# A change to a kernel

A Trainium2 kernel in raw Bass. Each change is traced through the code before it is run; then its result is given, and at the end why.

## The inputs

From the reference program:

~~~python
kernel_name = 'mk_macaron_d1_jaxref_r8_44e826'
~~~

The reference program's inputs, by name, type and shape:

~~~text
L0_attn_x: float32 [1, 2048, 128]
L0_attn_Wq: float32 [128, 128]
L0_attn_bq: float32 [128]
L0_attn_Wk: float32 [128, 128]
L0_attn_bk: float32 [128]
L0_attn_Wv: float32 [128, 128]
L0_attn_bv: float32 [128]
L0_attn_Wo: float32 [128, 128]
L0_attn_bo: float32 [128]
L0_ffn_ln1_w: float32 [128]
L0_ffn_ln2_w: float32 [128]
L0_ffn_wq: float32 [128, 128]
L0_ffn_wk: float32 [128, 64]
L0_ffn_wv: float32 [128, 64]
L0_ffn_wo: float32 [128, 128]
L0_ffn_router_w: float32 [128, 8]
L0_ffn_w_gate: float32 [8, 128, 448]
L0_ffn_w_up: float32 [8, 128, 448]
L0_ffn_w_down: float32 [8, 448, 128]
~~~

## The kernel

This version passes the check below. Parts that the changes do not touch are left out, as marked.

~~~python
import numpy as np
import concourse.bass as bass
from concourse import mybir
F32 = mybir.dt.float32
BF16 = mybir.dt.bfloat16
ALU = mybir.AluOpType
ACT = mybir.ActivationFunctionType
AX = mybir.AxisListType
T, D = 2048, 128
TT = T // 128
H, HD = 16, 8
HPG = 4
NG = H // HPG
CH = 512
NC = T // CH
TPC = CH // 128
KROWS = 96
GUARD = 9 * HD
E, M = 8, 448
MC, MR = 4, 112
NLAYER = 3
SCALE = float(1.0 / np.sqrt(np.float32(HD)))
MASKED = -1e30
LN_EPS, RMS_EPS = 1e-5, 1e-6
W_Q, W_QR, W_K, W_KR, W_V = range(5)
V_LN1, V_BV, V_BO, V_LN2 = range(4)
def core_schedule():
    chunks = []
    for g in range(NG):
        cs = list(range(NC))
        chunks += [(g, c) for c in (cs if g % 2 == 0 else cs[::-1])]
    maxima, due = [], []
    for j, (g, c) in enumerate(chunks):
# ... lines 34 to 41 left out
    total = len(steps)
# ... lines 43 to 96 left out
def macaron_kernel(nc, x_in, w5, b4, vecs, wo_w, rope, router, w_gate, w_up, w_down, out):
    def sb(name, shape, dt=F32):
        return nc.alloc_sbuf_tensor(name, shape, dt)
    xs = sb("xs", [128, TT, D])
    x1 = sb("x1", [128, TT, D])
    hT = sb("hT", [128, T])
# ... lines 103 to 108 left out
    arena = sb("arena", [128, 11 * CH])
    hn = onat
    def tmp(n):
        return arena[:, n * CH:(n + 1) * CH]
# ... lines 113 to 116 left out
    vbc = sb("vbc", [128, 4, D])
    oT = arena[:, 0:T]
    wos = sb("wos", [128, D])
    rts = sb("rts", [128, E])
    wgs = sb("wgs", [128, E, M])
    wus = sb("wus", [128, E, M])
    wds = sb("wds", [128, E, MC, D])
    identf = sb("identf", [128, 128])
    identb = sb("identb", [128, 128], BF16)
    mask_rows = sb("mask_rows", [128, 128], BF16)
    mask_cols = sb("mask_cols", [128, 128], BF16)
    revi = sb("revi", [128, E], mybir.dt.int32)
    rev = sb("rev", [128, E])
    stats = sb("stats", [128, TT, 6])
    mv = sb("mv", [128, TT, 2])
    rst = sb("rst", [128, 4, TT])
# ... lines 133 to 137 left out
    gw = rec[:, :, :].rearrange("p a (b t e) -> p (a b) t e", t=TT, e=E)
    gs = sb("gs", [128, 6, TT])
    ps = nc.alloc_psum_tensor("ps", [128, 8, CH], F32)
    pflat = probs[:, :, :, :].rearrange("p a h t -> p (a h t)")
    sgb = [pflat[:, i * CH:i * CH + M] for i in (0, 1)]
    acb = [pflat[:, i * CH:i * CH + M] for i in (2, 3)]
    atb = [pflat[0:MR, i * CH:(i + 1) * CH].rearrange("p (c t) -> p c t", c=MC) for i in (4, 5)]
    split = nc.dram_tensor("split", [2, 3, 128, T], BF16, kind="Internal").ap()
    guard = nc.dram_tensor("guard", [2, 3, 16, 128], BF16, kind="Internal").ap()
    sems = []
    def sem(name):
        s = nc.alloc_semaphore(name)
        sems.append(s)
        return s
    load_s = sem("load_s")
    const_s = sem("const_s")
    dve_s = sem("dve_s")
    pool_s = sem("pool_s")
# ... lines 156 to 194 left out
    h2_s = sem("h2_s")
    h2p_s = sem("h2p_s")
    h2t_s = sem("h2t_s")
    lg_s = sem("lg_s")
    mxl_s = sem("mxl_s")
    ex_s = sem("ex_s")
    gu_s = sem("gu_s")
    sg_s = sem("sg_s")
    ac_s = sem("ac_s")
    tp_s = sem("tp_s")
    at_s = sem("at_s")
    dn_s = sem("dn_s")
    acc_s = sem("acc_s")
    all_sems = range(min(s.num for s in sems), max(s.num for s in sems) + 1)
    assert len(all_sems) == len(sems)
    chunks, events = core_schedule()
    def group_end(g):
        return 2 * sum(TPC * (c + 1) for gg, c in chunks if gg <= g)
    pbuf = arena[:, 8 * CH:11 * CH].bitcast(BF16).rearrange("p (b l t) -> p b l t", b=2, l=3)
    def parts(i):
        return pbuf[:, i % 2, :, :]
    with nc.Block() as block:
        @block.sync
        def _(sp):
            sp.dma_start(xs[:, :, :], x_in.rearrange("(t p) d -> p t d", p=128)).then_inc(load_s, 16)
            sp.dma_start(rts[:, :], router).then_inc(load_s, 16)
            sp.dma_start(wgs[:, :, :], w_gate.rearrange("e d m -> d e m")).then_inc(load_s, 16)
            sp.dma_start(wus[:, :, :], w_up.rearrange("e d m -> d e m")).then_inc(load_s, 16)
            sp.dma_start(wds[0:MR, :, :, :], w_down.rearrange("e (c p) d -> p e c d", p=MR)).then_inc(load_s, 16)
            sp.wait_ge(load_s, 80)
        @block.gpsimd
        def _(pool):
            n = 0
            for tile, value in ((identf, 0.0), (identb, 0.0), (mask_rows, 0.0), (mask_cols, 0.0)):
                pool.memset(tile[:, :], value).then_inc(pool_s, 1)
                n += 1
            pool.iota(revi[:, :], pattern=[[-1, E]], base=E, channel_multiplier=0).then_inc(pool_s, 1)
            pool.wait_ge(pool_s, n + 1)
            for tile in (identf, identb):
                pool.affine_select(out=tile[:, :], in_=tile[:, :], compare_op=ALU.not_equal, fill=1.0,
                                   base=0, pattern=[[-1, 128]], channel_multiplier=1).then_inc(const_s, 1)
            pool.affine_select(out=mask_rows[:, :], in_=mask_rows[:, :], compare_op=ALU.is_ge, fill=MASKED,
                               base=0, pattern=[[-1, 128]], channel_multiplier=1).then_inc(const_s, 1)
            pool.affine_select(out=mask_cols[:, :], in_=mask_cols[:, :], compare_op=ALU.is_ge, fill=MASKED,
                               base=0, pattern=[[1, 128]], channel_multiplier=-1).then_inc(const_s, 1)
            pool.tensor_copy(rev[:, :], revi[:, :]).then_inc(const_s, 1)
            pool.wait_ge(const_s, 5)
        @block.vector
        def _(dve):
            dve.memset(vv[:, :, :, :], 1.0).then_inc(dve_s, 1)
            dve.memset(ka[64:96, :, :, :], 1.0).then_inc(dve_s, 1)
            dve.wait_ge(dve_s, 2)
    nc.all_engine_barrier(sems_to_clear=all_sems)
    with nc.Fori(0, NLAYER) as layer:
        with nc.Block() as block:
            @block.sync
            def _(sp):
                one = bass.ds(layer, 1)
                sp.dma_start(w5s[:, :, :], w5[one].rearrange("o p w d -> (o p) w d")).then_inc(par_s, 16)
                sp.dma_start(b4s[:, :], b4[one].rearrange("o p w -> (o p) w")).then_inc(par_s, 16)
                sp.dma_start(vbc[:, :, :].rearrange("p v d -> p (v d)"),
                             vecs[one].broadcast_to([128, 4 * D])).then_inc(par_s, 16)
                sp.dma_start(wos[:, :], wo_w[one].rearrange("o p d -> (o p) d")).then_inc(par_s, 16)
                sp.dma_start(rtab, rope[one].rearrange("o p a t -> (o p) a t")).then_inc(par_s, 16)
                for i in range(2 * NC):
                    c, which = i // 2, i % 2
                    sp.wait_ge(y2_s, i + 1)
                    sp.dma_start(split[which, :, :, c * CH:(c + 1) * CH].rearrange("l p t -> p l t"),
                                 parts(i)).then_inc(st_s[i % 2], 16)
                for k in (0, 1):
                    sp.wait_ge(st_s[k], 16 * NC)
            @block.vector
            def _(dve):
                n = [0]
                def link(ins):
                    n[0] += 1
                    ins.then_inc(dve_s, 1)
                    dve.wait_ge(dve_s, n[0])
# ... lines 273 to 277 left out
                link(ins)
                dve.tensor_scalar(rst[:, 0, :], mv[:, :, 1], LN_EPS, None, ALU.add).then_inc(var_s, 1)
                dve.wait_ge(std_s, 1)
                link(dve.reciprocal(rst[:, 1, :], rst[:, 0, :]))
# ... lines 282 to 288 left out
                link(ins)
                dve.tensor_scalar(rst[:, 2, :], rst[:, 2, :], 1.0 / D, RMS_EPS, ALU.mult, ALU.add).then_inc(var_s, 1)
                dve.wait_ge(std_s, 2)
                link(dve.reciprocal(rst[:, 3, :], rst[:, 2, :]))
                with dve.If(layer == 1):
                    dve.memset(rst[:, 0, :], 1.0).then_inc(dve_s, 1)
                with dve.If(layer != 1):
                    dve.tensor_copy(rst[:, 0, :], rst[:, 3, :]).then_inc(dve_s, 1)
                n[0] += 1
                dve.wait_ge(dve_s, n[0])
                dve.wait_ge(par_s, 80)
                for t in range(TT):
                    dve.scalar_tensor_tensor(hn[:, t, :], x1[:, t, :], rst[:, 0, t:t + 1], vbc[:, V_LN1, :],
                                             ALU.mult, ALU.mult).then_inc(hn_s, 1)
                def remainder(i):
                    dve.wait_ge(y0_s, i + 1)
                    dve.tensor_tensor(tmp(6 + i % 2), tmp(4 + i % 2), parts(i)[:, 0, :], ALU.subtract).then_inc(r_s, 1)
                for c in range(NC):
                    cols = slice(c * CH, (c + 1) * CH)
# ... lines 308 to 328 left out
            def _(pool):
                def third(i):
                    pool.wait_ge(y1_s, i + 1)
                    pool.tensor_tensor(parts(i)[:, 2, :], tmp(6 + i % 2), parts(i)[:, 1, :],
                                       ALU.subtract).then_inc(y2_s, 1)
                for i in range(2 * NC):
                    pool.wait_ge(rope_s, 2 * i + 2)
                    if i >= 2:
                        pool.wait_ge(r_s, i - 1)
                    pool.tensor_tensor(tmp(4 + i % 2), tmp(2 * (i % 2)), tmp(2 * (i % 2) + 1),
                                       ALU.add).then_inc(y_s, 1)
                    if i:
                        third(i - 1)
                third(2 * NC - 1)
            @block.scalar
            def _(act):
                act.wait_ge(var_s, 1)
                act.activation(rst[:, 0, :], rst[:, 0, :], ACT.Sqrt).then_inc(std_s, 1)
                act.wait_ge(var_s, 2)
                act.activation(rst[:, 2, :], rst[:, 2, :], ACT.Sqrt).then_inc(std_s, 1)
                def second(i):
                    act.wait_ge(r_s, i + 1)
                    act.activation(parts(i)[:, 1, :], tmp(6 + i % 2), ACT.Copy).then_inc(y1_s, 1)
                for c in range(NC):
                    act.wait_ge(htp_s, c + 1)
                    act.activation(hT[:, c * CH:(c + 1) * CH], ps[:, c % 2, :], ACT.Copy).then_inc(ht_s, 1)
                    for i in (2 * c, 2 * c + 1):
                        act.wait_ge(y_s, i + 1)
                        if i >= 2:
                            act.wait_ge(st_s[i % 2], 16 * (i // 2))
                        act.activation(parts(i)[:, 0, :], tmp(4 + i % 2), ACT.Copy).then_inc(y0_s, 1)
                        if i:
                            second(i - 1)
                second(2 * NC - 1)
            @block.tensor
            def _(pe):
                for c in range(NC):
                    for k in range(TPC):
                        t = TPC * c + k
                        pe.wait_ge(hn_s, t + 1)
                        if c >= 2:
                            pe.wait_ge(ht_s, c - 1)
                        ins = pe.transpose(ps[:, c % 2, k * 128:(k + 1) * 128], hn[:, t, :], identf[:, :])
                    ins.then_inc(htp_s, 1)
                    pe.wait_ge(ht_s, c + 1)
                    pe.wait_ge(par_s, 80)
                    for w in range(4):
                        if c:
                            pe.wait_ge(rope_s, 4 * (c - 1) + w + 1)
                        pe.matmul(ps[:, 2 + w, :], w5s[:, w, :], hT[:, c * CH:(c + 1) * CH],
                                  start=True, stop=True).then_inc(proj_s, 1)
                    if c >= 2:
                        pe.wait_ge(vv_s, c - 1)
                    for k in range(TPC):
                        t = TPC * c + k
                        ins = pe.matmul(ps[:, 6 + c % 2, k * 128:(k + 1) * 128], hT[:, t * 128:(t + 1) * 128],
                                        w5s[:, W_V, :], start=True, stop=True)
                    ins.then_inc(vp_s, 1)
        with nc.Block() as block:
            @block.sync
            def _(sp):
                def load(g):
                    b = g % 2
                    sp.wait_ge(zero_s, g + 1)
                    if g >= 2:
                        sp.wait_ge(scores_s, group_end(g - 2))
                    for s in range(9):
                        for which, level, dst in ((0, s % 3, qa), (1, s // 3, ka)):
                            src = split[which, level, g * HPG * HD:(g + 1) * HPG * HD, :]
                            sp.dma_start(dst[s * HD:(s + 1) * HD, b, :, :],
                                         src.rearrange("(h i) t -> i h t", i=HD)).then_inc(ld_s[g], 16)
                load(0)
                load(1)
                for ev in events:
                    if ev[0] == "maxout":
                        j = ev[1]
                        g, c = chunks[j]
                        sp.wait_ge(m3_s, j + 1)
                        if j >= 2:
                            sp.wait_ge(mrow_s[j % 2], 16 * (j // 2))
                        sp.dma_start(guard[j % 2].rearrange("l r t -> r l t"), m3[:, j % 2, :, :]).then_inc(gd_s[j % 2], 16)
                        sp.wait_ge(gd_s[j % 2], 16 * (j // 2 + 1))
                        sp.dma_start(qa[GUARD:GUARD + 3, g % 2, :, c * CH:(c + 1) * CH],
                                     guard[j % 2].rearrange("l (h q) t -> l h (q t)", h=HPG)).then_inc(mrow_s[j % 2], 16)
                    elif ev[0] == "reload" and ev[1] + 2 < NG:
                        load(ev[1] + 2)
            @block.tensor
            def _(pe):
                mi = 0
                pe.wait_ge(ot0_s, 1)
                for ev in events:
                    kind = ev[0]
                    if kind in ("rowmax", "maxout", "normalise"):
# ... lines 422 to 440 left out
                    elif kind == "maxout":
                        j = ev[1]
                        pe.wait_ge(mx_s, j + 1)
                        pe.transpose(ps[0:16, bank, 0:128], mx[:, j % 2, :], identf[:, :]).then_inc(mm_s, 1)
                    elif kind == "normalise":
                        j = ev[1]
# ... lines 447 to 486 left out
            def _(act):
                for ev in events:
                    if ev[0] == "scores":
                        _, s, j, kt, pair = ev
                        g, c = chunks[j]
                        n = CH - max(0, kt - TPC * c) * 128
                        u = 2 * s + pair
                        if s >= 2 and pair == 0:
                            act.wait_ge(pv_s, s - 1)
                        act.wait_ge(scores_s, u + 1)
                        act.activation(probs[:, s % 2, 2 * pair:2 * pair + 2, 0:n],
                                       ps[:, 2 * (u % 2):2 * (u % 2) + 2, 0:n], ACT.Exp,
                                       scale=SCALE).then_inc(exp_s, 1)
                    elif ev[0] == "evacuate":
                        j = ev[1]
                        act.wait_ge(pv_s, sum(TPC * (c + 1) for _, c in chunks[:j + 1]))
                        if j >= 2:
                            act.wait_ge(otn_s, j - 1)
                        act.activation(otf[:, j % 2, :], ps[:, 6 + j % 2, :], ACT.Copy).then_inc(otf_s, 1)
            @block.vector
            def _(dve):
                dve.memset(ps[:, 6:8, :], 0.0).then_inc(ot0_s, 1)
                mi = 0
                n = [0]
                def link(ins):
                    n[0] += 1
                    ins.then_inc(dvb_s, 1)
                    dve.wait_ge(dvb_s, n[0])
                for ev in events:
                    kind = ev[0]
                    if kind in ("rowmax", "maxout", "normalise"):
                        bank = 4 + mi % 2
                        mi += 1
                        dve.wait_ge(mm_s, mi)
                    if kind == "rowmax":
                        _, j, qt, h, kc = ev
                        g, c = chunks[j]
                        w = min(CH, (TPC * c + qt + 1) * 128 - kc * CH)
                        dve.tensor_reduce(mpart[:, j % 2, 4 * h + qt, kc:kc + 1], ps[:, bank, 0:w],
                                          axis=AX.X, op=ALU.max).then_inc(mfree_s, 1)
                        if qt == TPC - 1 and h == HPG - 1 and kc == c:
                            dve.wait_ge(mfree_s, mi)
                            if j >= 2:
                                dve.wait_ge(m3_s, j - 1)
                            dve.tensor_reduce(mx[:, j % 2, :], mpart[:, j % 2, :, 0:c + 1], axis=AX.X,
                                              op=ALU.max, negate=True).then_inc(mx_s, 1)
                    elif kind == "maxout":
                        j = ev[1]
                        if j >= 2:
                            dve.wait_ge(mrow_s[j % 2], 16 * (j // 2))
                        src = ps[0:16, bank, 0:128]
                        link(dve.tensor_copy(m3[:, j % 2, 0, :], src))
                        dve.tensor_tensor(mr[:, 0, :], src, m3[:, j % 2, 0, :], ALU.subtract).then_inc(mfree_s, 1)
                        dve.wait_ge(mfree_s, mi)
                        link(dve.tensor_copy(m3[:, j % 2, 1, :], mr[:, 0, :]))
                        dve.tensor_tensor(m3[:, j % 2, 2, :], mr[:, 0, :], m3[:, j % 2, 1, :],
                                          ALU.subtract).then_inc(m3_s, 1)
                    elif kind == "normalise":
                        j = ev[1]
                        g, c = chunks[j]
                        turned = ps[:, bank, :].rearrange("p (q h r) -> p q h r", q=TPC, r=32)
                        link(dve.reciprocal(rden[:, :, :, :], turned[:, :, :, HD:HD + 1]))
                        dve.tensor_tensor(
                            onat[:, TPC * c:TPC * (c + 1), 32 * g:32 * g + 32].rearrange("p q (h i) -> p q h i", i=HD),
                            turned[:, :, :, 0:HD], rden[:, :, :, :].broadcast_to([128, TPC, HPG, HD]),
                            ALU.mult).then_inc(mfree_s, 1)
                        dve.wait_ge(mfree_s, mi)
                        dve.engine_nop().then_inc(otn_s, 1)
            @block.gpsimd
            def _(pool):
                zeros = lambda b: qa[64:96, b, :, :].rearrange("p h t -> p (h t)").bitcast(F32)
                pool.memset(zeros(0), 0.0).then_inc(zero_s, 1)
                pool.memset(zeros(1), 0.0).then_inc(zero_s, 1)
                pool.wait_ge(zero_s, 2)
                for ev in events:
                    if ev[0] == "reload" and ev[1] + 2 < NG:
                        pool.wait_ge(scores_s, group_end(ev[1]))
                        pool.memset(zeros(ev[1] % 2), 0.0).then_inc(zero_s, 1)
                        pool.wait_ge(zero_s, ev[1] + 3)
        with nc.Block() as block:
            @block.tensor
            def _(pe):
                def project(c):
                    pe.wait_ge(ot_s, c + 1)
                    if c >= 2:
                        pe.wait_ge(x2_s, c - 1)
                    for k in range(TPC):
                        t = TPC * c + k
                        ins = pe.matmul(ps[:, 2 + c % 2, k * 128:(k + 1) * 128], oT[:, t * 128:(t + 1) * 128],
                                        wos[:, :], start=True, stop=True)
                    ins.then_inc(wo_s, 1)
                for c in range(NC):
                    if c >= 2:
                        pe.wait_ge(ot_s, c - 1)
                    for k in range(TPC):
                        ins = pe.transpose(ps[:, c % 2, k * 128:(k + 1) * 128], onat[:, TPC * c + k, :], identf[:, :])
                    ins.then_inc(otp_s, 1)
                    if c:
                        project(c - 1)
                project(NC - 1)
                for c in range(NC):
                    if c >= 2:
                        pe.wait_ge(h2t_s, c - 1)
                    for k in range(TPC):
                        t = TPC * c + k
                        pe.wait_ge(h2_s, t + 1)
                        ins = pe.transpose(ps[:, 4 + c % 2, k * 128:(k + 1) * 128], hn[:, t, :], identf[:, :])
                    ins.then_inc(h2p_s, 1)
                for t in range(TT):
                    pe.wait_ge(h2t_s, t // TPC + 1)
                    ins = pe.matmul(ps[:, 6, t * E:(t + 1) * E], hT[:, t * 128:(t + 1) * 128], rts[:, :],
                                    start=True, stop=True)
                ins.then_inc(lg_s, 1)
            @block.scalar
            def _(act):
                for c in range(NC):
                    act.wait_ge(otp_s, c + 1)
                    act.activation(oT[:, c * CH:(c + 1) * CH], ps[:, c % 2, :], ACT.Copy).then_inc(ot_s, 1)
                act.wait_ge(ms_s, 1)
                act.activation(rst[:, 2, :], rst[:, 2, :], ACT.Sqrt).then_inc(sd2_s, 1)
                for c in range(NC):
                    act.wait_ge(h2p_s, c + 1)
                    act.activation(hT[:, c * CH:(c + 1) * CH], ps[:, 4 + c % 2, :], ACT.Copy).then_inc(h2t_s, 1)
                act.wait_ge(mxl_s, 1)
                act.activation(gw[:, 0, :, :], gw[:, 0, :, :], ACT.Exp).then_inc(ex_s, 1)
            @block.vector
            def _(dve):
                n = [0]
                def link(ins):
                    n[0] += 1
                    ins.then_inc(dvc_s, 1)
                    dve.wait_ge(dvc_s, n[0])
                for c in range(NC):
                    dve.wait_ge(wo_s, c + 1)
                    rows = slice(TPC * c, TPC * (c + 1))
                    link(dve.tensor_tensor(rec[:, 0, :].rearrange("p (t d) -> p t d", d=D),
                                           ps[:, 2 + c % 2, :].rearrange("p (t d) -> p t d", d=D),
                                           vbc[:, V_BO:V_BO + 1, :].broadcast_to([128, TPC, D]), ALU.add))
                    y = rec[:, 0, :].rearrange("p (t d) -> p t d", d=D)
                    with dve.If(layer == 1):
                        dve.tensor_tensor(xs[:, rows, :], xs[:, rows, :], y, ALU.add).then_inc(x2_s, 1)
                    with dve.If(layer != 1):
                        dve.tensor_tensor(x1[:, rows, :], x1[:, rows, :], y, ALU.add).then_inc(x2_s, 1)
                    dve.wait_ge(x2_s, c + 1)
                for t in range(TT):
                    ins = dve.tensor_tensor_reduce(hn[:, t, :], x1[:, t, :], x1[:, t, :], 1.0, 0.0,
                                                   ALU.mult, ALU.add, rst[:, 2, t:t + 1])
                link(ins)
                dve.tensor_scalar(rst[:, 2, :], rst[:, 2, :], 1.0 / D, RMS_EPS, ALU.mult, ALU.add).then_inc(ms_s, 1)
                dve.wait_ge(sd2_s, 1)
                link(dve.reciprocal(rst[:, 3, :], rst[:, 2, :]))
                for t in range(TT):
                    dve.scalar_tensor_tensor(hn[:, t, :], x1[:, t, :], rst[:, 3, t:t + 1], vbc[:, V_LN2, :],
                                             ALU.mult, ALU.mult).then_inc(h2_s, 1)
                dve.wait_ge(lg_s, 1)
                lg = ps[:, 6, 0:TT * E].rearrange("p (t e) -> p t e", e=E)
                shape = [128, TT, E]
                def wide(k):
                    return gs[:, k, :].rearrange("p (t o) -> p t o", o=1).broadcast_to(shape)
                revb = rev[:, :].rearrange("p (o e) -> p o e", o=1).broadcast_to(shape)
                link(dve.tensor_reduce(gs[:, 0, :], lg, axis=AX.X, op=ALU.max))
                dve.tensor_tensor(gw[:, 0, :, :], lg, wide(0), ALU.subtract).then_inc(mxl_s, 1)
                dve.wait_ge(ex_s, 1)
                link(dve.tensor_reduce(gs[:, 1, :], gw[:, 0, :, :], axis=AX.X, op=ALU.add))
                link(dve.reciprocal(gs[:, 0, :], gs[:, 1, :]))
                link(dve.tensor_tensor(gw[:, 1, :, :], gw[:, 0, :, :], wide(0), ALU.mult))
                def pick(src, dst, peak, at):
                    link(dve.tensor_reduce(gs[:, peak, :], src, axis=AX.X, op=ALU.max))
                    link(dve.tensor_tensor(gw[:, 7, :, :], src, wide(peak), ALU.is_equal))
                    link(dve.tensor_tensor(gw[:, 7, :, :], gw[:, 7, :, :], revb, ALU.mult))
                    link(dve.tensor_reduce(gs[:, at, :], gw[:, 7, :, :], axis=AX.X, op=ALU.max))
                    link(dve.tensor_tensor(dst, revb, wide(at), ALU.is_equal))
                pick(gw[:, 1, :, :], gw[:, 2, :, :], 2, 3)
                link(dve.scalar_tensor_tensor(gw[:, 3, :, :], gw[:, 2, :, :], -2.0, gw[:, 1, :, :], ALU.mult, ALU.add))
                pick(gw[:, 3, :, :], gw[:, 4, :, :], 4, 3)
                link(dve.tensor_tensor(gs[:, 5, :], gs[:, 2, :], gs[:, 4, :], ALU.add))
                link(dve.reciprocal(gs[:, 0, :], gs[:, 5, :]))
                link(dve.tensor_tensor(gw[:, 5, :, :], gw[:, 2, :, :], gw[:, 4, :, :], ALU.add))
                link(dve.tensor_tensor(gw[:, 5, :, :], gw[:, 5, :, :], gw[:, 1, :, :], ALU.mult))
                link(dve.tensor_tensor(gw[:, 6, :, :], gw[:, 5, :, :], wide(0), ALU.mult))
        NU = E * TT
        with nc.Block() as block:
            @block.tensor
            def _(pe):
                with pe.If(layer != 1):
                    for i in range(NU + 2):
                        if i < NU:
                            e, t = divmod(i, TT)
                            if i >= 2:
                                pe.wait_ge(ac_s, i - 1)
                            for k, w in ((0, wgs), (1, wus)):
                                ins = pe.matmul(ps[:, 2 * (i % 2) + k, 0:M], hT[:, t * 128:(t + 1) * 128],
                                                w[:, e, :], start=True, stop=True)
                                ins.then_inc(gu_s, 1)
                        if 1 <= i <= NU:
                            u = i - 1
                            pe.wait_ge(ac_s, u + 1)
                            if u >= 2:
                                pe.wait_ge(at_s, u - 1)
                            for k in range(MC):
                                ins = pe.transpose(ps[0:MR, 4 + u % 2, k * 128:(k + 1) * 128],
                                                   acb[u % 2][:, k * MR:(k + 1) * MR], identf[:, :])
                            ins.then_inc(tp_s, 1)
                        if i >= 2:
                            u = i - 2
                            e = u // TT
                            pe.wait_ge(at_s, u + 1)
                            if u >= 2:
                                pe.wait_ge(acc_s, u - 1)
                            for k in range(MC):
                                ins = pe.matmul(ps[:, 6 + u % 2, 0:D], atb[u % 2][:, k, :], wds[0:MR, e, k, :],
                                                start=k == 0, stop=k == MC - 1)
                            ins.then_inc(dn_s, 1)
            @block.scalar
            def _(act):
                with act.If(layer != 1):
                    for i in range(NU + 1):
                        if i < NU:
                            act.wait_ge(gu_s, 2 * i + 1)
                            if i >= 2:
                                act.wait_ge(ac_s, i - 1)
                            act.activation(sgb[i % 2], ps[:, 2 * (i % 2), 0:M], ACT.Silu).then_inc(sg_s, 1)
                        if i:
                            u = i - 1
                            act.wait_ge(tp_s, u + 1)
                            if u >= 2:
                                act.wait_ge(dn_s, u - 1)
                            act.activation(atb[u % 2], ps[0:MR, 4 + u % 2, :].rearrange("p (c t) -> p c t", c=MC),
                                           ACT.Copy).then_inc(at_s, 1)
            @block.vector
            def _(dve):
                with dve.If(layer != 1):
                    for i in range(NU + 2):
                        if i < NU:
                            dve.wait_ge(sg_s, i + 1)
                            dve.wait_ge(gu_s, 2 * i + 2)
                            if i >= 2:
                                dve.wait_ge(tp_s, i - 1)
                            dve.tensor_tensor(acb[i % 2], sgb[i % 2], ps[:, 2 * (i % 2) + 1, 0:M],
                                              ALU.mult).then_inc(ac_s, 1)
                        if i >= 2:
                            u = i - 2
                            e, t = divmod(u, TT)
                            dve.wait_ge(dn_s, u + 1)
                            if u >= TT:
                                dve.wait_ge(acc_s, u - TT + 1)
                            dve.scalar_tensor_tensor(x1[:, t, :], ps[:, 6 + u % 2, 0:D], gw[:, 6, t, e:e + 1],
                                                     x1[:, t, :], ALU.mult, ALU.add).then_inc(acc_s, 1)
                    dve.wait_ge(acc_s, NU)
                    dve.scalar_tensor_tensor(xs[:, :, :].rearrange("p t d -> p (t d)"),
                                             x1[:, :, :].rearrange("p t d -> p (t d)"), 0.5,
                                             xs[:, :, :].rearrange("p t d -> p (t d)"),
                                             ALU.mult, ALU.add).then_inc(acc_s, 1)
        nc.all_engine_barrier(sems_to_clear=all_sems)
    with nc.Block() as block:
        @block.sync
        def _(sp):
            sp.dma_start(out.rearrange("(t p) d -> p t d", p=128), xs[:, :, :]).then_inc(load_s, 16)
            sp.wait_ge(load_s, 16)
def rotary_tables():
    i = np.arange(HD // 2, dtype=np.float32)
# ... lines 748 to 751 left out
    for angle, sign in ((ffn, -1.0), (att, 1.0), (ffn, -1.0)):
# ... lines 753 to 756 left out
        tabs.append(np.stack([np.tile(c8, (H, 1)), np.tile(s8, (H, 1))], 1))
    return np.ascontiguousarray(np.stack(tabs).astype(np.float32))
def kernel(**inputs):
# ... lines 760 to 766 left out
    def heads(w):
        return np.repeat(w.reshape(D, -1, HD), rep, axis=1).reshape(D, H * HD)
# ... lines 769 to 792 left out
    args = [nc.dram_tensor(k, b.shape, mybir.dt.from_np(b.dtype), kind="ExternalInput").ap() for k, b in arrays.items()]
    out = nc.dram_tensor("out", (T, D), F32, kind="ExternalOutput").ap()
# ... lines 795 to 798 left out
~~~

## The check

Each version is built for the chip and then run in the instruction-level simulator with its race detector on. The run must end, and the outputs must be finite and agree with the reference within bounds. A version can fail by a data race, a semaphore race, a deadlock, NaN or inf, wrong values, a read of memory that it has not written, or a refusal by the build. The simulator fills memory that was never written with NaN and refuses most reads of bytes that still belong to an earlier tile.

## Change 1, to the kernel above

~~~diff
--- before.py
+++ after.py
@@ -3,6 +3,7 @@
 from concourse import mybir
 F32 = mybir.dt.float32
 BF16 = mybir.dt.bfloat16
+I32 = mybir.dt.int32
 ALU = mybir.AluOpType
 ACT = mybir.ActivationFunctionType
 AX = mybir.AxisListType
@@ -24,6 +25,10 @@
 LN_EPS, RMS_EPS = 1e-5, 1e-6
 W_Q, W_QR, W_K, W_KR, W_V = range(5)
 V_LN1, V_BV, V_BO, V_LN2 = range(4)
+TOPK = 2
+NSLOT = (TOPK * T + E * 127) // 128
+ROW = D + 2
+XR, OR = 8, 4
 def core_schedule():
     chunks = []
     for g in range(NG):
@@ -121,6 +126,25 @@
     wgs = sb("wgs", [128, E, M])
     wus = sb("wus", [128, E, M])
     wds = sb("wds", [128, E, MC, D])
+    pay = arena[:, 0:TOPK * TT * ROW].rearrange("p (k t c) -> p k t c", k=TOPK, c=ROW)
+    xr0 = TOPK * TT * ROW
+    xring = arena[:, xr0:xr0 + XR * ROW].rearrange("p (b c) -> p b c", b=XR)
+    xt = hT[:, 0:2 * 128].rearrange("p (b t) -> p b t", b=2)
+    obuf = hT[:, 256:256 + OR * D].rearrange("p (b d) -> p b d", b=OR)
+    padrow = sb("padrow", [128, ROW])
+    rowid = sb("rowid", [128, TOPK, TT], I32)
+    below = sb("below", [128, 128])
+    ones = sb("ones", [128, 128])
+    kstep = sb("kstep", [128, TT])
+    jstep = sb("jstep", [128, NSLOT])
+    before = sb("before", [128, E, E])
+    inti = sb("inti", [128, NSLOT + TT], I32)
+    rw = sb("rw", [128, NSLOT * E])
+    cnt = sb("cnt", [128, 4, E])
+    posf = sb("posf", [128, TOPK, TT])
+    posi = sb("posi", [128, TOPK, TT], I32)
+    etf = sb("etf", [128, NSLOT])
+    eti = sb("eti", [128, NSLOT], I32)
     identf = sb("identf", [128, 128])
     identb = sb("identb", [128, 128], BF16)
     mask_rows = sb("mask_rows", [128, 128], BF16)
@@ -144,6 +168,8 @@
     atb = [pflat[0:MR, i * CH:(i + 1) * CH].rearrange("p (c t) -> p c t", c=MC) for i in (4, 5)]
     split = nc.dram_tensor("split", [2, 3, 128, T], BF16, kind="Internal").ap()
     guard = nc.dram_tensor("guard", [2, 3, 16, 128], BF16, kind="Internal").ap()
+    sent = nc.dram_tensor("sent", [NSLOT * 128, ROW], F32, kind="Internal").ap()
+    results = nc.dram_tensor("results", [TOPK * T, D], F32, kind="Internal").ap()
     sems = []
     def sem(name):
         s = nc.alloc_semaphore(name)
@@ -198,13 +224,24 @@
     lg_s = sem("lg_s")
     mxl_s = sem("mxl_s")
     ex_s = sem("ex_s")
+    rk_s = sem("rk_s")
+    rank_s = sem("rank_s")
+    payw_s = sem("payw_s")
+    reset_s = sem("reset_s")
+    sent_s = sem("sent_s")
+    x_s = [sem(f"tile{k}_s") for k in range(XR)]
+    xtp_s = sem("xtp_s")
+    xt_s = sem("xt_s")
     gu_s = sem("gu_s")
     sg_s = sem("sg_s")
     ac_s = sem("ac_s")
     tp_s = sem("tp_s")
     at_s = sem("at_s")
     dn_s = sem("dn_s")
-    acc_s = sem("acc_s")
+    ob_s = sem("ob_s")
+    res_s = [sem(f"res{k}_s") for k in range(OR)]
+    fin_s = [sem(f"fin{k}_s") for k in range(TOPK)]
+    end_s = sem("end_s")
     all_sems = range(min(s.num for s in sems), max(s.num for s in sems) + 1)
     assert len(all_sems) == len(sems)
     chunks, events = core_schedule()
@@ -229,7 +266,22 @@
                 pool.memset(tile[:, :], value).then_inc(pool_s, 1)
                 n += 1
             pool.iota(revi[:, :], pattern=[[-1, E]], base=E, channel_multiplier=0).then_inc(pool_s, 1)
-            pool.wait_ge(pool_s, n + 1)
+            pool.iota(inti[:, 0:NSLOT], pattern=[[1, NSLOT]], base=0, channel_multiplier=0).then_inc(pool_s, 1)
+            pool.iota(inti[:, NSLOT:], pattern=[[128, TT]], base=0, channel_multiplier=0).then_inc(pool_s, 1)
+            pool.iota(rowid[:, :, :], pattern=[[T, TOPK], [128, TT]], base=0, channel_multiplier=1).then_inc(pool_s, 1)
+            pool.memset(padrow[:, :], 0.0).then_inc(pool_s, 1)
+            pool.memset(below[:, :], 0.0).then_inc(pool_s, 1)
+            pool.memset(ones[:, :], 1.0).then_inc(pool_s, 1)
+            pool.memset(before[:, :, :], 0.0).then_inc(pool_s, 1)
+            pool.wait_ge(pool_s, n + 8)
+            pool.iota(padrow[:, D + 1:D + 2].bitcast(I32), pattern=[[0, 1]], base=TOPK * T,
+                      channel_multiplier=1).then_inc(const_s, 1)
+            pool.affine_select(out=below[:, :], in_=below[:, :], compare_op=ALU.is_ge, fill=1.0,
+                               base=0, pattern=[[-1, 128]], channel_multiplier=1).then_inc(const_s, 1)
+            pool.affine_select(out=before[:, :, :], in_=before[:, :, :], compare_op=ALU.is_ge, fill=1.0,
+                               base=0, pattern=[[-1, E], [1, E]], channel_multiplier=0).then_inc(const_s, 1)
+            pool.tensor_copy(jstep[:, :], inti[:, 0:NSLOT]).then_inc(const_s, 1)
+            pool.tensor_copy(kstep[:, :], inti[:, NSLOT:]).then_inc(const_s, 1)
             for tile in (identf, identb):
                 pool.affine_select(out=tile[:, :], in_=tile[:, :], compare_op=ALU.not_equal, fill=1.0,
                                    base=0, pattern=[[-1, 128]], channel_multiplier=1).then_inc(const_s, 1)
@@ -238,7 +290,7 @@
             pool.affine_select(out=mask_cols[:, :], in_=mask_cols[:, :], compare_op=ALU.is_ge, fill=MASKED,
                                base=0, pattern=[[1, 128]], channel_multiplier=-1).then_inc(const_s, 1)
             pool.tensor_copy(rev[:, :], revi[:, :]).then_inc(const_s, 1)
-            pool.wait_ge(const_s, 5)
+            pool.wait_ge(const_s, 10)
         @block.vector
         def _(dve):
             dve.memset(vv[:, :, :, :], 1.0).then_inc(dve_s, 1)
@@ -399,6 +451,9 @@
                                          src.rearrange("(h i) t -> i h t", i=HD)).then_inc(ld_s[g], 16)
                 load(0)
                 load(1)
+                sp.dma_start(sent.rearrange("(j p) c -> p j c", p=128),
+                             padrow[:, :].rearrange("p (o c) -> p o c", o=1).broadcast_to([128, NSLOT, ROW])
+                             ).then_inc(reset_s, 16)
                 for ev in events:
                     if ev[0] == "maxout":
                         j = ev[1]
@@ -412,6 +467,7 @@
                                      guard[j % 2].rearrange("l (h q) t -> l h (q t)", h=HPG)).then_inc(mrow_s[j % 2], 16)
                     elif ev[0] == "reload" and ev[1] + 2 < NG:
                         load(ev[1] + 2)
+                sp.wait_ge(reset_s, 16)
             @block.tensor
             def _(pe):
                 mi = 0
@@ -590,13 +646,17 @@
                     for k in range(TPC):
                         t = TPC * c + k
                         pe.wait_ge(h2_s, t + 1)
-                        ins = pe.transpose(ps[:, 4 + c % 2, k * 128:(k + 1) * 128], hn[:, t, :], identf[:, :])
+                        ins = pe.transpose(ps[:, 4 + c % 2, k * 128:(k + 1) * 128], pay[:, 0, t, 0:D], identf[:, :])
                     ins.then_inc(h2p_s, 1)
                 for t in range(TT):
                     pe.wait_ge(h2t_s, t // TPC + 1)
                     ins = pe.matmul(ps[:, 6, t * E:(t + 1) * E], hT[:, t * 128:(t + 1) * 128], rts[:, :],
                                     start=True, stop=True)
                 ins.then_inc(lg_s, 1)
+                pe.wait_ge(rk_s, 1)
+                taken = gw[:, 5, :, :].rearrange("p t e -> p (t e)")
+                pe.matmul(ps[:, 7, 0:TT * E], below[:, :], taken, start=True, stop=True)
+                pe.matmul(ps[:, 7, TT * E:2 * TT * E], ones[:, :], taken, start=True, stop=True).then_inc(rank_s, 1)
             @block.scalar
             def _(act):
                 for c in range(NC):
@@ -636,7 +696,7 @@
                 dve.wait_ge(sd2_s, 1)
                 link(dve.reciprocal(rst[:, 3, :], rst[:, 2, :]))
                 for t in range(TT):
-                    dve.scalar_tensor_tensor(hn[:, t, :], x1[:, t, :], rst[:, 3, t:t + 1], vbc[:, V_LN2, :],
+                    dve.scalar_tensor_tensor(pay[:, 0, t, 0:D], x1[:, t, :], rst[:, 3, t:t + 1], vbc[:, V_LN2, :],
                                              ALU.mult, ALU.mult).then_inc(h2_s, 1)
                 dve.wait_ge(lg_s, 1)
                 lg = ps[:, 6, 0:TT * E].rearrange("p (t e) -> p t e", e=E)
@@ -659,26 +719,107 @@
                 pick(gw[:, 1, :, :], gw[:, 2, :, :], 2, 3)
                 link(dve.scalar_tensor_tensor(gw[:, 3, :, :], gw[:, 2, :, :], -2.0, gw[:, 1, :, :], ALU.mult, ALU.add))
                 pick(gw[:, 3, :, :], gw[:, 4, :, :], 4, 3)
+                dve.tensor_tensor(gw[:, 5, :, :], gw[:, 2, :, :], gw[:, 4, :, :], ALU.add).then_inc(rk_s, 1)
                 link(dve.tensor_tensor(gs[:, 5, :], gs[:, 2, :], gs[:, 4, :], ALU.add))
                 link(dve.reciprocal(gs[:, 0, :], gs[:, 5, :]))
-                link(dve.tensor_tensor(gw[:, 5, :, :], gw[:, 2, :, :], gw[:, 4, :, :], ALU.add))
-                link(dve.tensor_tensor(gw[:, 5, :, :], gw[:, 5, :, :], gw[:, 1, :, :], ALU.mult))
-                link(dve.tensor_tensor(gw[:, 6, :, :], gw[:, 5, :, :], wide(0), ALU.mult))
-        NU = E * TT
+                for k in range(TOPK):
+                    dve.tensor_tensor(pay[:, k, :, D], gs[:, 2 + 2 * k, :], gs[:, 0, :], ALU.mult)
+                dve.wait_ge(rank_s, 1)
+                tot = gw[:, 0, :, :]
+                link(dve.tensor_copy(tot, ps[:, 7, TT * E:2 * TT * E].rearrange("p (t e) -> p t e", e=E)))
+                a, b = tot, 3
+                step = 1
+                while step < TT:
+                    dst = gw[:, b, :, :]
+                    dve.tensor_copy(dst[:, 0:step, :], a[:, 0:step, :])
+                    link(dve.tensor_tensor(dst[:, step:TT, :], a[:, step:TT, :], a[:, 0:TT - step, :], ALU.add))
+                    a, b = dst, 10 - b
+                    step *= 2
+                total = a[:, TT - 1:TT, :]
+                link(dve.tensor_tensor(gw[:, 6, :, :], a, tot, ALU.subtract))
+                over = rw[:, 0:E * TT].rearrange("p (e k) -> p e k", e=E)
+                link(dve.tensor_tensor(over, total.rearrange("p o e -> p e o").broadcast_to([128, E, TT]),
+                                       kstep[:, :].rearrange("p (o k) -> p o k", o=1).broadcast_to([128, E, TT]),
+                                       ALU.is_gt))
+                link(dve.tensor_reduce(cnt[:, 0, :], over, axis=AX.X, op=ALU.add))
+                tri = rw[:, 0:E * E].rearrange("p (e f) -> p e f", e=E)
+                link(dve.tensor_tensor(tri, cnt[:, 0:1, :].broadcast_to([128, E, E]), before[:, :, :], ALU.mult))
+                link(dve.tensor_reduce(cnt[:, 1, :], tri, axis=AX.X, op=ALU.add))
+                link(dve.tensor_tensor(cnt[:, 2, :], cnt[:, 0, :], cnt[:, 1, :], ALU.add))
+                past = rw[:, 0:NSLOT * E].rearrange("p (j e) -> p j e", e=E)
+                link(dve.tensor_tensor(past, jstep[:, :].rearrange("p (j o) -> p j o", o=1).broadcast_to([128, NSLOT, E]),
+                                       cnt[:, 2:3, :].broadcast_to([128, NSLOT, E]), ALU.is_ge))
+                link(dve.tensor_reduce(etf[:, :], past, axis=AX.X, op=ALU.add))
+                dve.tensor_scalar(eti[:, :], etf[:, :], float(E - 1), None, ALU.min)
+                link(dve.tensor_scalar(cnt[:, 3, :], cnt[:, 1, :], 128.0, None, ALU.mult))
+                link(dve.tensor_tensor(gw[:, 6, :, :], gw[:, 6, :, :], cnt[:, 3:4, :].broadcast_to([128, TT, E]), ALU.add))
+                link(dve.tensor_tensor(gw[:, 6, :, :], gw[:, 6, :, :],
+                                       ps[:, 7, 0:TT * E].rearrange("p (t e) -> p t e", e=E), ALU.add))
+                link(dve.tensor_tensor(gw[:, 3, :, :], gw[:, 6, :, :], gw[:, 2, :, :], ALU.mult))
+                link(dve.tensor_tensor(gw[:, 7, :, :], gw[:, 6, :, :], gw[:, 4, :, :], ALU.mult))
+                dve.tensor_reduce(posf[:, 0, :], gw[:, 3, :, :], axis=AX.X, op=ALU.add)
+                link(dve.tensor_reduce(posf[:, 1, :], gw[:, 7, :, :], axis=AX.X, op=ALU.add))
+                link(dve.tensor_copy(posi[:, :, :], posf[:, :, :]))
+            @block.gpsimd
+            def _(pool):
+                pool.wait_ge(h2_s, TT)
+                for k in range(TOPK):
+                    pool.tensor_copy(pay[:, k, :, D + 1].bitcast(I32), rowid[:, k, :])
+                pool.tensor_copy(pay[:, 1, :, 0:D], pay[:, 0, :, 0:D])
         with nc.Block() as block:
+            @block.gpsimd
+            def _(pool):
+                with pool.If(layer != 1):
+                    for k in range(TOPK):
+                        for t in range(TT):
+                            pool.indirect_dma_start(sent, bass.IndirectOffsetOnAxis(ap=posi[:, k, t:t + 1], axis=0),
+                                                    pay[:, k, t, :], None).then_inc(sent_s, 16)
+                    for u in range(NSLOT):
+                        pool.wait_ge(ob_s, u + 1)
+                        pool.indirect_dma_start(
+                            results,
+                            bass.IndirectOffsetOnAxis(ap=xring[:, u % XR, D + 1:D + 2].bitcast(I32), axis=0),
+                            obuf[:, u % OR, :], None, bounds_check=TOPK * T - 1,
+                            oob_is_err=False).then_inc(res_s[u % OR], 16)
+            @block.sync
+            def _(sp):
+                with sp.If(layer != 1):
+                    sp.wait_ge(sent_s, 16 * TOPK * TT)
+                    for u in range(NSLOT):
+                        if u >= XR:
+                            v = u - XR
+                            sp.wait_ge(res_s[v % OR], 16 * (v // OR + 1))
+                        sp.dma_start(xring[:, u % XR, :], sent[u * 128:(u + 1) * 128, :]).then_inc(x_s[u % XR], 16)
+                    for k in range(OR):
+                        sp.wait_ge(res_s[k], 16 * len(range(k, NSLOT, OR)))
+                    for k in range(TOPK):
+                        sp.dma_start(arena[:, k * T:(k + 1) * T].rearrange("p (t d) -> p t d", d=D),
+                                     results[k * T:(k + 1) * T, :].rearrange("(t p) d -> p t d", p=128)
+                                     ).then_inc(fin_s[k], 16)
             @block.tensor
             def _(pe):
+                def turn(u):
+                    pe.wait_ge(x_s[u % XR], 16 * (u // XR + 1))
+                    if u:
+                        pe.wait_ge(xt_s, u)
+                    pe.transpose(ps[:, 7, 0:128], xring[:, u % XR, 0:D], identf[:, :]).then_inc(xtp_s, 1)
                 with pe.If(layer != 1):
-                    for i in range(NU + 2):
-                        if i < NU:
-                            e, t = divmod(i, TT)
+                    turn(0)
+                    experts = []
+                    for i in range(NSLOT + 2):
+                        if i + 1 < NSLOT:
+                            turn(i + 1)
+                        if i < NSLOT:
+                            expert = pe.value_load(eti[0:1, i:i + 1], min_val=0, max_val=E - 1)
+                            experts.append(expert)
+                            pe.wait_ge(xt_s, i + 1)
                             if i >= 2:
                                 pe.wait_ge(ac_s, i - 1)
                             for k, w in ((0, wgs), (1, wus)):
-                                ins = pe.matmul(ps[:, 2 * (i % 2) + k, 0:M], hT[:, t * 128:(t + 1) * 128],
-                                                w[:, e, :], start=True, stop=True)
-                                ins.then_inc(gu_s, 1)
-                        if 1 <= i <= NU:
+                                pe.matmul(ps[:, 2 * (i % 2) + k, 0:M], xt[:, i % 2, :],
+                                          w[:, bass.ds(expert, 1), :].rearrange("p o m -> p (o m)"),
+                                          start=True, stop=True).then_inc(gu_s, 1)
+                        if 1 <= i <= NSLOT:
                             u = i - 1
                             pe.wait_ge(ac_s, u + 1)
                             if u >= 2:
@@ -689,19 +830,27 @@
                             ins.then_inc(tp_s, 1)
                         if i >= 2:
                             u = i - 2
-                            e = u // TT
                             pe.wait_ge(at_s, u + 1)
-                            if u >= 2:
-                                pe.wait_ge(acc_s, u - 1)
+                            if u:
+                                pe.wait_ge(ob_s, u)
                             for k in range(MC):
-                                ins = pe.matmul(ps[:, 6 + u % 2, 0:D], atb[u % 2][:, k, :], wds[0:MR, e, k, :],
+                                ins = pe.matmul(ps[:, 6, 0:D], atb[u % 2][:, k, :],
+                                                wds[0:MR, bass.ds(experts[u], 1), k, :].rearrange("p o d -> p (o d)"),
                                                 start=k == 0, stop=k == MC - 1)
                             ins.then_inc(dn_s, 1)
             @block.scalar
             def _(act):
+                def copy_turned(u):
+                    act.wait_ge(xtp_s, u + 1)
+                    if u >= 2:
+                        act.wait_ge(gu_s, 2 * (u - 1))
+                    act.activation(xt[:, u % 2, :], ps[:, 7, 0:128], ACT.Copy).then_inc(xt_s, 1)
                 with act.If(layer != 1):
-                    for i in range(NU + 1):
-                        if i < NU:
+                    copy_turned(0)
+                    for i in range(NSLOT + 1):
+                        if i + 1 < NSLOT:
+                            copy_turned(i + 1)
+                        if i < NSLOT:
                             act.wait_ge(gu_s, 2 * i + 1)
                             if i >= 2:
                                 act.wait_ge(ac_s, i - 1)
@@ -716,27 +865,29 @@
             @block.vector
             def _(dve):
                 with dve.If(layer != 1):
-                    for i in range(NU + 2):
-                        if i < NU:
+                    for i in range(NSLOT + 2):
+                        if i < NSLOT:
+                            dve.wait_ge(x_s[i % XR], 16 * (i // XR + 1))
                             dve.wait_ge(sg_s, i + 1)
                             dve.wait_ge(gu_s, 2 * i + 2)
                             if i >= 2:
                                 dve.wait_ge(tp_s, i - 1)
-                            dve.tensor_tensor(acb[i % 2], sgb[i % 2], ps[:, 2 * (i % 2) + 1, 0:M],
-                                              ALU.mult).then_inc(ac_s, 1)
+                            dve.scalar_tensor_tensor(acb[i % 2], sgb[i % 2], xring[:, i % XR, D:D + 1],
+                                                     ps[:, 2 * (i % 2) + 1, 0:M], ALU.mult, ALU.mult).then_inc(ac_s, 1)
                         if i >= 2:
                             u = i - 2
-                            e, t = divmod(u, TT)
                             dve.wait_ge(dn_s, u + 1)
-                            if u >= TT:
-                                dve.wait_ge(acc_s, u - TT + 1)
-                            dve.scalar_tensor_tensor(x1[:, t, :], ps[:, 6 + u % 2, 0:D], gw[:, 6, t, e:e + 1],
-                                                     x1[:, t, :], ALU.mult, ALU.add).then_inc(acc_s, 1)
-                    dve.wait_ge(acc_s, NU)
-                    dve.scalar_tensor_tensor(xs[:, :, :].rearrange("p t d -> p (t d)"),
-                                             x1[:, :, :].rearrange("p t d -> p (t d)"), 0.5,
+                            if u >= OR:
+                                dve.wait_ge(res_s[u % OR], 16 * (u // OR))
+                            dve.tensor_copy(obuf[:, u % OR, :], ps[:, 6, 0:D]).then_inc(ob_s, 1)
+                    flat = x1[:, :, :].rearrange("p t d -> p (t d)")
+                    for k in range(TOPK):
+                        dve.wait_ge(fin_s[k], 16)
+                        dve.tensor_tensor(flat, flat, arena[:, k * T:(k + 1) * T], ALU.add).then_inc(end_s, 1)
+                        dve.wait_ge(end_s, k + 1)
+                    dve.scalar_tensor_tensor(xs[:, :, :].rearrange("p t d -> p (t d)"), flat, 0.5,
                                              xs[:, :, :].rearrange("p t d -> p (t d)"),
-                                             ALU.mult, ALU.add).then_inc(acc_s, 1)
+                                             ALU.mult, ALU.add).then_inc(end_s, 1)
         nc.all_engine_barrier(sems_to_clear=all_sems)
     with nc.Block() as block:
         @block.sync
~~~

### Trace

1. Hunks in order.
- Constants: NSLOT=(4096+1016)//128=39, ROW=130, XR=8, OR=4.
- SBUF: `pay` and `xring` in arena, `xt` and `obuf` in hT, 14 small tensors. DRAM: `sent`, `results`.
- Semaphores: rk, rank, payw, reset, sent, x[8], xtp, xt, ob, res[4], fin[2], end in; acc out.
- Setup Pool: iotas, memsets, selects; waits n+8 and 10.
- Attention SP: reset of `sent`, reset_s.
- Router block: normalised rows go to `pay`; PE counts in bank 7; DVE positions; Pool fills ids and the second copy.
- Expert block: scatter, 39 slots with a loaded expert number, banks 0-7, scatter to `results`, read back, two adds.

2. Space. arena has 5632 columns; pay takes 2*16*130=4160, xring 1040 more, ending at 5200. xt is hT 0:256, obuf 256:768. New tensors add about 4.3 KB; the full total cannot be formed because several allocations are left out. The new semaphores add a net two dozen or so, against the 256 on the core, of which some are reserved.

3. Setup. Pool_s: 4 memsets, 4 iotas, 4 memsets = 12 = n+8. Const_s: 5 new plus 5 old = 10. `below` keeps 0 where p-j>=0 and becomes 1 for p<j, so matmul output j counts earlier partitions. `before` is 1 for f<e. padrow's id is 4096+p, written after its memset is waited for.

4. Does pay overwrite oT while PE reads it? oT is arena 0:2048. DVE reaches the pay writes only after `dve.wait_ge(x2_s, c + 1)` for c=3, behind wo_s=4, so every projection has finished. Pool starts at h2_s>=16, later still. Pool writes columns D+1 and the k=1 rows 0:D; DVE later writes only column D. The bytes are disjoint.

5. PE reads `taken`=gw5 after rk_s, which the gw5 add itself increments. Two start=True matmuls share bank 7, columns 0:128 and 128:256. The Trainium skill's PSUM page says the start flag clears bits, not data, so the first result survives. DVE reads bank 7 only after rank_s, on the second matmul; matmuls complete in program order.

6. Position arithmetic. Scan steps 1,2,4,8 write gw3, gw7, gw3, gw7; the final a is gw7, and each read is linked. The unlinked copy precedes a linked add on the strict-FIFO Vector queue. gw6=a-tot is the prefix over tiles. `over` counts k with total>128k, k=0..15, which is ceil(total/128) up to 2048. The sum of tiles is at most 39. cnt1 is the first tile, cnt2 the end; `past` counts ends at or below j, capped at 7. pos = prefix + 128*start + rank, masked by gw2 and gw4; positions are unique and below 4992. The gate peak/(peak1+peak2) equals the removed product. gw3 and gw7 are reused only after their last reads.

7. Does anything order Pool's three payload copies before the scatters? They carry no increment, and `payw_s` is declared but unused. The scatters are in the next `nc.Block()`. An engine-to-DMA order through Pool's queue alone would not be enough, since issue is not completion. What remains is the block boundary. Its exit is not printed. The final update of xs, `.then_inc(end_s, 1)` (formerly acc_s), is likewise never waited for before the output DMA, and only the block exit and `nc.all_engine_barrier` separate them; a boundary that waits for completion closes both, but the router block has only the exit. This stays the weakest access. DVE's column-D writes are covered by later links.

8. Reset of sent: padrow is repeated to 39 tiles, and SP waits reset_s 16 before leaving the block. The 32 scatters total 512 on sent_s, and SP waits for exactly 512. No partial count is used. Unwritten rows keep zeros, weight 0 and an id of at least 4096.

9. xring. x_s[u%8] for u=0 needs 16, u=8 needs 32, u=38 (slot 6) needs 80. SP reloads u only after res_s for v=u-8: for u=8, res_s[0]>=16; for u=38, v=30, res_s[2]>=128. That scatter was issued after ob_s>=v+1, hence after DVE read the weight and PE had turned the slot. The index read by Pool is ordered through DVE's x_s wait and ob_s. Can two DMAs share res_s in flight? DVE holds copy u until res_s[u%4]>=16*(u//4), so scatter u-4 has landed before u is issued. The DMA page's warning on two DMAs sharing a semaphore is met.

10. Turn and xt. i=0: PE turn(1) needs xt_s>=1, given by copy_turned(0). ACT copy_turned(1) has no gu wait. i=1: turn(2) needs xt_s 2; copy_turned(2) needs gu_s 2, given at PE i=0. i=20: turn(21) needs xt_s 21; copy_turned(20) needed gu_s 38, slots 0..18. xt[u%2] is free because slot u-2 is done. i=38: no turn; gates need xt_s 39. Bank 7 is rewritten only after xt_s>=u.

11. Down path. At i=2, PE needs at_s 1 and no ob. At i=20, u=18 needs ob_s 18, given by DVE iteration 19, which needs sg_s 20, raised by ACT after gu_s 39, and gu_s 40 and dn_s 18, raised by PE in iteration 19. At i=40, u=38 needs ob_s 38, from DVE iteration 39. No cycle appears. Bank 6 alternates under dn_s and ob_s; banks 0-3 under ac_s, 4-5 under at_s.

12. Operand legality. The new scalar_tensor_tensor has one PSUM input, an SBUF tensor and a [128,1] SBUF scalar. Pool touches no PSUM. eti is int32, linked in the earlier block, read by PE as a register; 39 loads are live across up to two later trips. Whether register allocation handles them is builder behaviour.

13. Tail. SP waits the full counts on res_s (10,10,10,9 trips). Every row 0..4095 of results is written once; ids above 4095 are dropped by bounds_check. arena 0:4096 ends before xring at 4160, and pay's readers finished at sent_s 512. The fin_s and end_s waits order both adds, then the 0.5 step. Layer 1 skips the block on all engines.

14. Weighing. No fault is certain. The riskiest access is the scatter's read of the Pool-written payload, closed only by the block boundary; register supply and space come next. The forecast is a pass, with a data race as the alternative.

Verdict before the run: it passes the check (chance of passing: 72 in 100).

### Result

The version failed with a semaphore race.

~~~text
SemaphoreRace: Pool (I-10608) drains, which waits for semaphore $159 sent_s to reach 1024, the software DGE's count for the DMAs it queued on it, but the semaphore is at 512 after being decremented or cleared without a dma_reset: on hardware Pool is still waiting (dma_reset the semaphore before clearing it).
~~~

## Trying a fix

Pool's drain expects 1024 on `sent_s` but finds 512. The scatters run in layers 0 and 2 only. Each of those layers queues TOPK * TT = 32 DMAs of 16, which is 512; the software DGE counts 1024 over both. The closing `nc.all_engine_barrier(sems_to_clear=all_sems)` zeroes the semaphore between them, so layer 2 brings it back to 512 only. The change set this off by issuing `indirect_dma_start` from Pool on semaphores made with `sem()`, all of which are cleared. The four `res_s` have the same slip: 10, 10, 10 and 9 scatters per active layer. A repair must keep the semaphores level with the queue's count. Leaving these five out of the cleared range, and adding layer 0's total to the layer-2 waits of SP and Vector, uses only printed constructs and keeps every wait exact.

~~~diff
--- before.py
+++ after.py
@@ -229,5 +229,4 @@
     payw_s = sem("payw_s")
     reset_s = sem("reset_s")
-    sent_s = sem("sent_s")
     x_s = [sem(f"tile{k}_s") for k in range(XR)]
     xtp_s = sem("xtp_s")
@@ -240,9 +239,11 @@
     dn_s = sem("dn_s")
     ob_s = sem("ob_s")
-    res_s = [sem(f"res{k}_s") for k in range(OR)]
     fin_s = [sem(f"fin{k}_s") for k in range(TOPK)]
     end_s = sem("end_s")
     all_sems = range(min(s.num for s in sems), max(s.num for s in sems) + 1)
     assert len(all_sems) == len(sems)
+    sent_s = nc.alloc_semaphore("sent_s")
+    res_s = [nc.alloc_semaphore(f"res{k}_s") for k in range(OR)]
+    res_all = [16 * len(range(k, NSLOT, OR)) for k in range(OR)]
     chunks, events = core_schedule()
     def group_end(g):
@@ -784,17 +785,20 @@
             @block.sync
             def _(sp):
-                with sp.If(layer != 1):
-                    sp.wait_ge(sent_s, 16 * TOPK * TT)
+                def move(past):
+                    sp.wait_ge(sent_s, 16 * TOPK * TT * (past + 1))
                     for u in range(NSLOT):
                         if u >= XR:
                             v = u - XR
-                            sp.wait_ge(res_s[v % OR], 16 * (v // OR + 1))
+                            sp.wait_ge(res_s[v % OR], past * res_all[v % OR] + 16 * (v // OR + 1))
                         sp.dma_start(xring[:, u % XR, :], sent[u * 128:(u + 1) * 128, :]).then_inc(x_s[u % XR], 16)
                     for k in range(OR):
-                        sp.wait_ge(res_s[k], 16 * len(range(k, NSLOT, OR)))
+                        sp.wait_ge(res_s[k], (past + 1) * res_all[k])
                     for k in range(TOPK):
                         sp.dma_start(arena[:, k * T:(k + 1) * T].rearrange("p (t d) -> p t d", d=D),
                                      results[k * T:(k + 1) * T, :].rearrange("(t p) d -> p t d", p=128)
                                      ).then_inc(fin_s[k], 16)
+                for past in (0, 1):
+                    with sp.If(layer == 2 * past):
+                        move(past)
             @block.tensor
             def _(pe):
@@ -865,5 +869,5 @@
             @block.vector
             def _(dve):
-                with dve.If(layer != 1):
+                def combine(past):
                     for i in range(NSLOT + 2):
                         if i < NSLOT:
@@ -879,5 +883,5 @@
                             dve.wait_ge(dn_s, u + 1)
                             if u >= OR:
-                                dve.wait_ge(res_s[u % OR], 16 * (u // OR))
+                                dve.wait_ge(res_s[u % OR], past * res_all[u % OR] + 16 * (u // OR))
                             dve.tensor_copy(obuf[:, u % OR, :], ps[:, 6, 0:D]).then_inc(ob_s, 1)
                     flat = x1[:, :, :].rearrange("p t d -> p (t d)")
@@ -889,4 +893,7 @@
                                              xs[:, :, :].rearrange("p t d -> p (t d)"),
                                              ALU.mult, ALU.add).then_inc(end_s, 1)
+                for past in (0, 1):
+                    with dve.If(layer == 2 * past):
+                        combine(past)
         nc.all_engine_barrier(sems_to_clear=all_sems)
     with nc.Block() as block:
~~~

After layer 2 `sent_s` stands at 1024 and `res_s` at 320, 320, 320 and 288, matching what Pool queued. Layer 2 waits start from 512 and from 160 or 144, so no old increment satisfies them. Allocation after the range keeps the length assertion true. The risks are the doubled SP and Vector bodies, how the builder handles them, and a fault in the closing steps that the message hid. Layer 0 already ran, so a pass is likely. Chance of passing: 82 in 100.

The patched version passed the check.

The pass bears out that keeping the five semaphores out of the clear cures the fault; no part was tested alone, and the patched version was not run on a chip. Every scatter and wait remains, with no order added. It gives up the clear and one shared SP and Vector body: `layer == 2 * past` names only layers 0 and 2, so the code now relies on `NLAYER = 3`.

## Why change 1 failed

The deciding rule comes from the message: the software DGE keeps its own count of the DMAs that Pool queued on a semaphore, and a clear without a `dma_reset` leaves that count standing. The Trainium skill's DMA page asks for a dedicated semaphore, 0 at first use. In the printed parts of the earlier kernel every DMA was issued by `sp`, so the barrier's clear met no such count. For a chip the message predicts that Pool is still waiting; no chip run is shown.

The trace in hindsight. Step 8 stopped at one pass: "the 32 scatters total 512 on sent_s, and SP waits for exactly 512". Step 13 did the same for `res_s` and then noted "Layer 1 skips the block on all engines". No step ran layer 2, the second pass through the scatters. It was assumed that a cleared semaphore leaves nothing behind. Step 7 quoted `nc.all_engine_barrier` but weighed it only as an ordering point, not as a clear of semaphores that Pool's DMAs had incremented. Step 14 therefore named the payload read as the riskiest access and left the clear out of its forecast.

The printed code had the signs: `nc.Fori(0, NLAYER)` with `NLAYER = 3`, `sems_to_clear=all_sems`, and the first `pool.indirect_dma_start` calls.

Step 7's open question, the payload copies ordered only by the block boundary, is not touched by the patched version and was not reported in either run. The arithmetic of steps 2, 3, 9 and 10 recounts correctly.

To carry over. When a change issues DMAs from Pool inside a loop whose barrier clears semaphores, trace a second executed pass. Check that each semaphore those DMAs increment either stays out of the clear, with later waits raised by the earlier total, or gets a `dma_reset`, after its full count, before the clear.
